# Pacing the row gathers of the destination-side segment sums against the matmul walk

A Trainium2 kernel in raw Bass, reviewed for correctness before it was run.

## The reference

~~~python
import numpy as np
import jax
import jax.numpy as jnp
def _softmax(x, axis=-1):
    return jax.nn.softmax(x, axis=axis)
def _gelu(x):
    return jax.nn.gelu(x, approximate=True)
def _silu(x):
    return jax.nn.silu(x)
def _sigmoid(x):
    return jax.nn.sigmoid(x)
def _layernorm(x, axis=-1, eps=1e-05):
    m = jnp.mean(x, axis=axis, keepdims=True)
    v = jnp.var(x, axis=axis, keepdims=True)
    return (x - m) / jnp.sqrt(v + eps)
def _scatter_add(tgt, idx, src, axis=0):
    return tgt.at[idx].add(src)
def _segment_sum(src, seg, n):
    return jax.ops.segment_sum(src, seg, n)
kernel_name = 'mk_gnn_preln_d4_gnn_r32_21708d'
def setup_inputs(seed: int=0):
    np.random.seed(seed)
    _w = jnp.asarray
    def _rec_inputs():
        import jax
        import jax.numpy as jnp
        _gk = jax.random.key(seed)
        x = -0.0005121 + 1.001 * jax.random.normal(jax.random.fold_in(_gk, 1), (50000, 64), jnp.float32)
        src = jax.random.randint(jax.random.fold_in(_gk, 2), (50000,), 0, 50000, jnp.int32)
        dst = jnp.minimum((50000 * jax.random.uniform(jax.random.fold_in(_gk, 3), (50000,)) ** 2.0).astype(jnp.int32), 49999)
        _o = jnp.argsort(dst, stable=True)
        src = src[_o]
        dst = dst[_o]
        edge_attr_64 = -5.3897e-05 + 0.999841 * jax.random.normal(jax.random.fold_in(_gk, 12), (50000, 64), jnp.float32)
        edge_type_64 = jax.random.randint(jax.random.fold_in(_gk, 14), (50000,), 0, 64, jnp.int32)
        return (x, src, dst, edge_attr_64, edge_type_64)
    x, src, dst, edge_attr_64, edge_type_64 = _rec_inputs()
    def _L0_gnn_setup():
        import jax, jax.numpy as jnp
        import numpy as np
        N_NODES = 50000
        N_EDGES = 12500
        DIM = 64
        HEADS = 4
        BN_EPS = 1e-05
        def glorot(key, shape, fan_in, fan_out):
            std = np.sqrt(6.0 / (fan_in + fan_out))
            return jax.random.uniform(key, shape, jnp.float32, -std, std)
        def segment_softmax(a, seg, num_segments):
            m = jax.ops.segment_max(a, seg, num_segments=num_segments)
            e = jnp.exp(a - m[seg])
            s = jax.ops.segment_sum(e, seg, num_segments=num_segments)
            return e / (s[seg] + 1e-16)
        key = jax.random.key(seed)
        ks = jax.random.split(key, 6)
        x = jax.random.normal(ks[0], (N_NODES, DIM), jnp.float32)
        edge_attr = jax.random.normal(ks[1], (N_EDGES, DIM), jnp.float32)
        edge_index = jax.random.randint(ks[2], (2, N_EDGES), 0, N_NODES, jnp.int64)
        W = glorot(ks[3], (2 * DIM, HEADS * DIM), 2 * DIM, HEADS * DIM)
        att = glorot(ks[4], (1, HEADS, 2 * DIM), 2 * DIM, 1)
        bias = jnp.zeros((DIM,), jnp.float32)
        bn_gamma = jnp.ones((HEADS,), jnp.float32)
        bn_beta = jnp.zeros((HEADS,), jnp.float32)
        return {'x': x, 'edge_attr': edge_attr, 'W': W, 'att': att, 'bias': bias, 'bn_gamma': bn_gamma, 'bn_beta': bn_beta, 'edge_index': edge_index}
    _L0_gnn_all = _L0_gnn_setup()
    _L0_gnn_in = {k: v for k, v in _L0_gnn_all.items() if k in ('W', 'att', 'bias', 'bn_gamma', 'bn_beta')}
    del _L0_gnn_all
    def _L1_gnn_setup():
        import jax, jax.numpy as jnp
        import numpy as np
        N_NODES = 50000
        N_EDGES = 25000
        D_FEAT = 64
        key = jax.random.key(seed)
        k1, k2, k3 = jax.random.split(key, 3)
        xs = jax.random.normal(k1, (N_NODES, D_FEAT), dtype=jnp.float32)
        src = jax.random.randint(k2, (N_EDGES,), 0, N_NODES, dtype=jnp.int32)
        dst = jax.random.randint(k3, (N_EDGES,), 0, N_NODES, dtype=jnp.int32)
        return {'xs': xs, 'src': src, 'dst': dst}
    _L1_gnn_all = _L1_gnn_setup()
    _L1_gnn_in = {k: v for k, v in _L1_gnn_all.items() if k in ()}
    del _L1_gnn_all
    def _L2_gnn_setup():
        import jax, jax.numpy as jnp
        import numpy as np
        N_NODES = 3125
        N_EDGES = 1250000
        EMBED_DIM = 64
        N_RELATIONS = 64
        key = jax.random.key(seed)
        k1, k2, k3, k4, k5, k6 = jax.random.split(key, 6)
        entity_emb = jax.random.normal(k1, (N_NODES, EMBED_DIM), dtype=jnp.float32)
        heads = jax.random.randint(k2, (N_EDGES,), 0, N_NODES)
        rels = jax.random.randint(k3, (N_EDGES,), 0, N_RELATIONS)
        tails = jax.random.randint(k4, (N_EDGES,), 0, N_NODES)
        rel_embed = 0.01 * jax.random.normal(k5, (N_RELATIONS, EMBED_DIM), dtype=jnp.float32)
        limit = float(np.sqrt(6.0 / (EMBED_DIM + EMBED_DIM)))
        W = jax.random.uniform(k6, (EMBED_DIM, EMBED_DIM), dtype=jnp.float32, minval=-limit, maxval=limit)
        return {'entity_emb': entity_emb, 'heads': heads, 'rels': rels, 'tails': tails, 'rel_embed': rel_embed, 'W': W}
    _L2_gnn_all = _L2_gnn_setup()
    _L2_gnn_in = {k: v for k, v in _L2_gnn_all.items() if k in ('rel_embed', 'W')}
    del _L2_gnn_all
    def _L3_gnn_setup():
        import jax, jax.numpy as jnp
        import numpy as np
        N_NODES = 3125
        N_EDGES = 50000
        IN_FEATS = 64
        OUT_FEATS = 64
        K_HOPS = 2
        key = jax.random.key(seed)
        k1, k2, k3, k4, k5, k6, k7 = jax.random.split(key, 7)
        feat = jax.random.normal(k1, (N_NODES, IN_FEATS), dtype=jnp.float32)
        src = jax.random.randint(k2, (N_EDGES,), 0, N_NODES, dtype=jnp.int64)
        dst = jax.random.randint(k3, (N_EDGES,), 0, N_NODES, dtype=jnp.int64)
        s = 1.0 / np.sqrt(IN_FEATS)
        W = jax.random.uniform(k4, (OUT_FEATS, IN_FEATS), jnp.float32, -s, s)
        b = jax.random.uniform(k5, (OUT_FEATS,), jnp.float32, -s, s)
        Wr = jax.random.uniform(k6, (OUT_FEATS, IN_FEATS), jnp.float32, -s, s)
        br = jax.random.uniform(k7, (OUT_FEATS,), jnp.float32, -s, s)
        return {'feat': feat, 'W': W, 'b': b, 'Wr': Wr, 'br': br, 'src': src, 'dst': dst}
    _L3_gnn_all = _L3_gnn_setup()
    _L3_gnn_in = {k: v for k, v in _L3_gnn_all.items() if k in ('W', 'b', 'Wr', 'br')}
    del _L3_gnn_all
    return {'x': x, 'src': src, 'dst': dst, 'edge_attr_64': edge_attr_64, 'edge_type_64': edge_type_64, 'L0_gnn_W': _L0_gnn_in['W'], 'L0_gnn_att': _L0_gnn_in['att'], 'L0_gnn_bias': _L0_gnn_in['bias'], 'L0_gnn_bn_gamma': _L0_gnn_in['bn_gamma'], 'L0_gnn_bn_beta': _L0_gnn_in['bn_beta'], 'L2_gnn_rel_embed': _L2_gnn_in['rel_embed'], 'L2_gnn_W': _L2_gnn_in['W'], 'L3_gnn_W': _L3_gnn_in['W'], 'L3_gnn_b': _L3_gnn_in['b'], 'L3_gnn_Wr': _L3_gnn_in['Wr'], 'L3_gnn_br': _L3_gnn_in['br']}
def reference(x, src, dst, edge_attr_64, edge_type_64, L0_gnn_W, L0_gnn_att, L0_gnn_bias, L0_gnn_bn_gamma, L0_gnn_bn_beta, L2_gnn_rel_embed, L2_gnn_W, L3_gnn_W, L3_gnn_b, L3_gnn_Wr, L3_gnn_br):
    import jax
    import jax.numpy as jnp
    def _L0_gnn_ref(x, edge_attr, W, att, bias, bn_gamma, bn_beta, edge_index):
        import jax, jax.numpy as jnp
        import numpy as np
        N_NODES = 50000
        N_EDGES = 12500
        DIM = 64
        HEADS = 4
        BN_EPS = 1e-05
        def glorot(key, shape, fan_in, fan_out):
            std = np.sqrt(6.0 / (fan_in + fan_out))
            return jax.random.uniform(key, shape, jnp.float32, -std, std)
        def segment_softmax(a, seg, num_segments):
            m = jax.ops.segment_max(a, seg, num_segments=num_segments)
            e = jnp.exp(a - m[seg])
            s = jax.ops.segment_sum(e, seg, num_segments=num_segments)
            return e / (s[seg] + 1e-16)
        act = jax.nn.softplus
        i, j = (edge_index[0], edge_index[1])
        x_i = x[i]
        x_j = x[j]
        out_i = act(jnp.concatenate([x_i, edge_attr], -1) @ W).reshape(-1, HEADS, DIM)
        out_j = act(jnp.concatenate([x_j, edge_attr], -1) @ W).reshape(-1, HEADS, DIM)
        alpha = act((jnp.concatenate([out_i, out_j], -1) * att).sum(-1))
        mu = alpha.mean(0)
        var = alpha.var(0)
        alpha = (alpha - mu) * jax.lax.rsqrt(var + BN_EPS) * bn_gamma + bn_beta
        alpha = act(alpha)
        alpha = segment_softmax(alpha, i, N_NODES)
        msg = out_j * alpha[:, :, None]
        aggr = jax.ops.segment_sum(msg, i, num_segments=N_NODES)
        out = aggr.mean(1) + bias
        return out
    def _L1_gnn_ref(xs, src, dst):
        import jax, jax.numpy as jnp
        import numpy as np
        N_NODES = 50000
        N_EDGES = 25000
        D_FEAT = 64
        gathered = xs[src]
        sums = jax.ops.segment_sum(gathered, dst, num_segments=N_NODES)
        counts = jax.ops.segment_sum(jnp.ones((src.shape[0],), dtype=xs.dtype), dst, num_segments=N_NODES)
        return sums / jnp.maximum(counts, 1.0)[:, None]
    def _L2_gnn_ref(entity_emb, heads, rels, tails, rel_embed, W):
        import jax, jax.numpy as jnp
        import numpy as np
        N_NODES = 3125
        N_EDGES = 1250000
        EMBED_DIM = 64
        N_RELATIONS = 64
        n, D = entity_emb.shape
        e_h = entity_emb[heads]
        e_t = entity_emb[tails]
        e_r = rel_embed[rels]
        gate = jnp.tanh(e_h + e_r)
        score = jnp.sum(e_t * gate, axis=-1)
        score = score - jax.lax.stop_gradient(jnp.max(score))
        exp_s = jnp.exp(score)
        s_sum = jax.ops.segment_sum(exp_s, heads, num_segments=n)
        attn = exp_s / (s_sum[heads] + 1e-10)
        agg = jax.ops.segment_sum(attn[:, None] * e_t, heads, num_segments=n)
        out = (entity_emb + agg) @ W.T
        return jax.nn.leaky_relu(out, negative_slope=0.2)
    def _L3_gnn_ref(feat, W, b, Wr, br, src, dst):
        import jax, jax.numpy as jnp
        import numpy as np
        N_NODES = 3125
        N_EDGES = 50000
        IN_FEATS = 64
        OUT_FEATS = 64
        K_HOPS = 2
        n = feat.shape[0]
        deg = jax.ops.segment_sum(jnp.ones_like(dst, dtype=feat.dtype), dst, num_segments=n)
        inv_sqrt = jnp.where(deg > 0, deg, 1.0) ** (-0.5)
        h = feat
        for _ in range(K_HOPS):
            h = h * inv_sqrt[:, None]
            msg = h[src]
            h = jax.ops.segment_sum(msg, dst, num_segments=n)
            h = h * inv_sqrt[:, None]
        out = h @ W.T + b
        out = out + feat @ Wr.T + br
        return out
    edge_index = jnp.stack([src, dst])
    h = jnp.maximum(_layernorm(x, axis=-1), 0.0)
    x = x + _L0_gnn_ref(h, edge_attr_64, L0_gnn_W, L0_gnn_att, L0_gnn_bias, L0_gnn_bn_gamma, L0_gnn_bn_beta, edge_index)
    h = jnp.maximum(_layernorm(x, axis=-1), 0.0)
    x = x + _L1_gnn_ref(h, src, dst)
    h = jnp.maximum(_layernorm(x, axis=-1), 0.0)
    x = x + _L2_gnn_ref(h, src, edge_type_64, dst, L2_gnn_rel_embed, L2_gnn_W)
    h = jnp.maximum(_layernorm(x, axis=-1), 0.0)
    x = x + _L3_gnn_ref(h, L3_gnn_W, L3_gnn_b, L3_gnn_Wr, L3_gnn_br, src, dst)
    return x
_drawn_inputs = setup_inputs
def setup_inputs(seed=0):
    import zlib
    import numpy as np
    out = dict(_drawn_inputs(seed))
    spreads = {'L0_gnn_bias': (0.0, 0.1), 'L0_gnn_bn_gamma': (1.0, 0.6), 'L0_gnn_bn_beta': (0.0, 2.0)}
    factors = {'L2_gnn_rel_embed': 45.608}
    for name, (base, spread) in spreads.items():
        noise = np.random.default_rng([zlib.crc32(name.encode()), seed]).standard_normal(out[name].shape)
        drawn = base * np.exp(spread * noise) if base else spread * noise
        out[name] = jnp.asarray(drawn.astype(out[name].dtype))
    for name, factor in factors.items():
        out[name] = (out[name] * factor).astype(out[name].dtype)
    return out
~~~

## The kernel before

This version passed the check below.

Parts that the change does not touch are left out, as marked.

~~~python
import concourse.bass as bass
from concourse import mybir
from contextlib import ExitStack
P = 128
D = 64
N = 50000
TILES = 392
NPAD = TILES * P
K = 4
CHUNK = K * P
CHUNKS = TILES // K
LAST_REAL = N - (CHUNKS - 1) * CHUNK
NS = {"first": 5, "l0": 5, "l2": 6}
OS = 6
GS = 4
LAG = 2
ROWS = 8
NCHUNKS = TILES // ROWS
SORT_N = 1 << 16
SORT_F = SORT_N // P
HEADS = 4
SPLIT = 32384
NEG_TOP = 0xFFFF - 0x80
POS_OFF = SPLIT - 0x80
BIG = 1e30
CLAMP = 30.0
LOG_TOP = 40.0
LN_EPS = 1e-5
SEGS = 32
SEG_LEN = NPAD // SEGS
STEPS = 2 * TILES
GROUPS = STEPS // 4
REGS = 20
RING = 16
WIDE = D + 1
ROOT_GUESS = float(0x1FBD1DF5)
EDGE, SRC, DST = range(3)
fp32 = mybir.dt.float32
bf16 = mybir.dt.bfloat16
i32 = mybir.dt.int32
u32 = mybir.dt.uint32
ALU = mybir.AluOpType
ACT = mybir.ActivationFunctionType
AX = mybir.AxisListType.X
def gnn_kernel(nc, x, rec, src, dst, ident, w0, att, bias0, gamma, beta, samehead,
               rel, w2, w3, b3, br3, out):
    ctx = ExitStack()
    def dram(name, shape, dt=fp32):
        return nc.dram_tensor(name, shape, dt, kind="Internal").ap()
    h0 = dram("h0", (NPAD, D))
# ... lines 51 to 59 left out
    same_src = dram("same_src", (SORT_N,))
    sp_j = dram("sp_j", (CHUNKS, P, K * HEADS * D))
    logits = dram("logits", (HEADS, NPAD))
    shares = dram("shares", (HEADS, NPAD))
    types_row = dram("types_row", (TILES, P))
    with ctx:
        def sb_in(c, name, shape, dt=fp32):
            return c.enter_context(nc.sbuf_tensor("sb_" + name, shape, dt))
        def ps_in(c, name, shape):
            return c.enter_context(nc.psum_tensor("ps_" + name, shape, fp32))
        def sem_in(c, name):
            return nc.alloc_semaphore(name=name)
        def sb(name, shape, dt=fp32):
            return sb_in(ctx, name, shape, dt)
        def sem(name):
            return ctx.enter_context(nc.semaphore(name))
        by_src = sb("by_src", [P, SORT_F, 3], i32)
        by_dst = sb("by_dst", [P, SORT_F], i32)
        type_of = sb("type_of", [P, TILES])
        inv_cnt = sb("inv_cnt", [P, TILES])
        inv_root = sb("inv_root", [P, TILES])
        near_key = [sb(f"near_key{a}", [P, STEPS]) for a in range(2)]
        step_table = [sb(f"step_table{a}", [1, GROUPS // 2 * REGS], i32) for a in range(2)]
        chunk_end = [sb(f"chunk_end{a}", [1, 64], i32) for a in range(2)]
        lane = sb("lane", [P, P])
        eye = sb("eye", [P, P])
        pid = sb("pid", [P, 1])
        minus_half = sb("minus_half", [P, ROWS])
        ready = sem("ready")
        node_stack = ExitStack()
        node = [sb_in(node_stack, f"node{a}", [P, SORT_F + 2]) for a in range(2)]
        def await_in_loop(eng, semaphore, value):
            eng.wait_ge(semaphore, value)
            eng.sem_inc(ready, 1)
        def fresh(m, slots):
            return isinstance(m, int) and m < slots
        def pipeline(eng, count, parts, slots=2, peel_last=False):
            most = max(lag for _, lag in parts)
            low = (most + 2 * slots - 1) // slots * slots
            high = (count - 1 if peel_last else count) // slots * slots
            def straight(n):
                for f, lag in parts:
                    m = n - lag
                    if 0 <= m < count:
                        f(m, m % slots, m // slots, m < slots)
            for n in range(low):
                straight(n)
            with eng.Fori(low // slots, high // slots) as i:
                for r in range(slots):
                    for f, lag in parts:
                        s = (r - lag) % slots
                        f(i * slots + (r - lag), s, i + (r - lag - s) // slots, False)
            for n in range(high, count + most):
                straight(n)
        def times(s, slots):
            return (CHUNKS - s + slots - 1) // slots
        def rows_of(table, m, width=None):
            return table.rearrange("(c p k) f -> p c (k f)", p=P, k=ROWS)[:, bass.ds(m, 1), :]
# ... lines 118 to 135 left out
        def node_pass(kind, x_in, x_new, h_new):
# ... lines 137 to 139 left out
            with ExitStack() as c:
# ... lines 141 to 328 left out
                if kind == "l2":
                    @block.tensor
                    def _(pe):
# ... lines 332 to 348 left out
                        def turn_h(m, s, h, first):
# ... lines 350 to 355 left out
                            ins.then_inc(fs["ht"], 1)
                        def last(m, s, h, first):
                            await_in_loop(pe, fs["htc"], m + 1)
                            if not fresh(m, 2):
# ... lines 360 to 373 left out
        FS = 6
        FRONT = 50
# ... lines 376 to 402 left out
        with ExitStack() as c:
# ... lines 404 to 436 left out
            FIRST_CROSS = 10
            TURNS = 2 * (17 - FIRST_CROSS)
            @block.sync
            def _(sp):
                sp.dma_start(raw[0][:, :], src.rearrange("(p f) -> p f", p=P)).then_inc(loaded, 16)
                sp.dma_start(raw[1][:, :], dst.rearrange("(p f) -> p f", p=P)).then_inc(loaded, 16)
                sp.dma_start(eye[:, :], ident).then_inc(loaded, 16)
                sp.dma_start(far[:, :], dst[0:NPAD].rearrange("(p t) -> p t", p=P)).then_inc(far_in, 16)
                hold(sp, 0, FRONT)
# ... lines 446 to 452 left out
            def _(dve):
# ... lines 454 to 461 left out
                dve.wait_ge(far_in, 16)
                v.tensor_scalar(far_parts[0][:, :], far[:, :], 7, 7, ALU.logical_shift_right, ALU.bitwise_and).then_inc(far_made, 1)
                v.tensor_scalar(far_parts[1][:, :], far[:, :], 127, 3, ALU.bitwise_and, ALU.logical_shift_left).then_inc(far_made, 1)
                v.tensor_scalar(far_parts[2][:, :], far[:, :], 0x1FC00, None, ALU.bitwise_and).then_inc(far_made, 1)
# ... lines 466 to 470 left out
                v.tensor_copy(pid[:, :], pidi[:, :]).then_inc(signed, 1)
                v.tensor_scalar(signs_t[:, 0:1], pidi[:, :], 1, None, ALU.logical_shift_right).then_inc(signed, 1)
                dve.wait_ge(signed, 2)
                v.tensor_tensor(signs_t[:, 1:2], pidi[:, :], signs_t[:, 0:1], ALU.bitwise_xor).then_inc(signed, 1)
# ... lines 475 to 505 left out
                for a in range(2):
                    after(a)
                    flip(a, 0, 1, 1, 0)
                    flip(a, 0, 1, 1, 1)
                def stage(a, bit, last):
                    s, t = key[a][at[a]], key[a][1 - at[a]]
                    sv = s[:, :].rearrange("p (g two s) -> p g two s", two=2, s=1 << bit)
# ... lines 513 to 573 left out
                for a in range(2):
                    after(a)
                    v.scalar_tensor_tensor(node[a][:, 1:SORT_F + 1], high[a][:, :], float(POS_OFF), work[a][:, :],
                                           ALU.add, ALU.add).then_inc(decoded[a], 1)
                def rows(a, to, of):
                    link(a, v.tensor_scalar(high_part[a][:, :], of, 7, 7, ALU.logical_shift_right, ALU.bitwise_and))
                    link(a, v.tensor_scalar(low_part[a][:, :], of, 127, 3, ALU.bitwise_and, ALU.logical_shift_left))
# ... lines 581 to 597 left out
            FINALS = [(0, load_f[0], by_src[:, :, EDGE], 2), (0, row_key, by_src[:, :, SRC], 2),
                      (1, load_f[1], by_dst[:, :], 2)]
            @block.tensor
            def _(pe):
# ... lines 602 to 607 left out
                for k in range(FIRST_CROSS, 17):
                    for half in range(2):
                        n = 2 * (k - FIRST_CROSS) + half
                        for a in range(2):
# ... lines 612 to 615 left out
                            for j in range(4):
                                piece = s[:, j * P:(j + 1) * P] if half == 0 else \
                                    s.rearrange("p (q j) -> p j q", j=4)[:, j, :]
                                ins = nc.tensor.transpose(turned[a][:, j, :], piece, eye[:, :])
                            ins.then_inc(back[a], 1)
                            at[a] = 1 - at[a]
                            at[a] = (at[a] + (k - 7 if half == 0 else 7 + 1)) % 2
                for n, (a, source, _, made) in enumerate(FINALS):
                    pe.wait_ge(decoded[a], made)
                    for j in range(4):
                        ins = nc.tensor.transpose(final[n][:, j, :], source[:, j * P:(j + 1) * P], eye[:, :])
                    ins.then_inc(final_t, 1)
            @block.scalar
# ... lines 629 to 648 left out
                for n, (_, _, target, _) in enumerate(FINALS):
                    act.wait_ge(final_t, n + 1)
                    nc.scalar.copy(target.rearrange("p (q j) -> p j q", j=4), final[n][:, :, :]).then_inc(final_c, 1)
                act.wait_ge(flags_out, 16)
        with ExitStack() as c:
            c.enter_context(nc.cleanup_on_exit())
            HALF = STEPS // 2
            step_i = sb_in(c, "step_i", [P, STEPS], i32)
            step_no = sb_in(c, "step_no", [P, STEPS])
            lane_i = sb_in(c, "lane_i", [P, P], i32)
            tile_i = sb_in(c, "tile_i", [P, 4], i32)
            tile_no = sb_in(c, "tile_no", [P, 4])
            last_i = [sb_in(c, f"last_i{a}", [P, 4], i32) for a in range(2)]
            last = [sb_in(c, f"last{a}", [P, 4]) for a in range(2)]
            bound = sb_in(c, "bound", [P, 1])
            past = [sb_in(c, f"past{a}", [P, STEPS]) for a in range(2)]
            edge_tile = [sb_in(c, f"edge_tile{a}", [P, STEPS]) for a in range(2)]
            node_tile = [sb_in(c, f"node_tile{a}", [P, STEPS]) for a in range(2)]
            picked = [[sb_in(c, f"picked{a}{j}", [P, STEPS]) for j in range(4)] for a in range(2)]
            below_end = [sb_in(c, f"below_end{a}", [P, STEPS]) for a in range(2)]
            ends = [sb_in(c, f"ends{a}", [P, 1]) for a in range(2)]
            all_ones = sb_in(c, "all_ones", [P, P])
            ei = [sb_in(c, f"ei{a}", [1, STEPS], i32) for a in range(2)]
            ni = [sb_in(c, f"ni{a}", [1, STEPS], i32) for a in range(2)]
            slot_i = [sb_in(c, f"slot_i{a}", [1, STEPS], i32) for a in range(2)]
            part_i = [sb_in(c, f"part_i{a}", [1, GROUPS // 2], i32) for a in range(2)]
            full_i = [sb_in(c, f"full_i{a}", [1, GROUPS // 2], i32) for a in range(2)]
            ps_tile = [ps_in(c, f"p_tile{a}", [P, 2, 512]) for a in range(2)]
            ps_key = [ps_in(c, f"p_key{a}", [P, 2, 512]) for a in range(2)]
            p_made = sem_in(c, "p_made")
            p_dve = [sem_in(c, f"p_dve{a}") for a in range(2)]
# ... lines 680 to 689 left out
            def _(pool):
                for a in range(2):
                    pool.memset(step_table[a][:, :], 0).then_inc(p_made, 1)
                pool.iota(tile_i[:, :], pattern=[[1, 4]], base=0, channel_multiplier=4).then_inc(p_made, 1)
                pool.iota(step_i[:, :], pattern=[[1, STEPS]], base=0, channel_multiplier=0).then_inc(p_made, 1)
                pool.iota(lane_i[:, :], pattern=[[1, P]], base=0, channel_multiplier=0).then_inc(p_made, 1)
                pool.memset(all_ones[:, :], 1.0).then_inc(p_made, 1)
                fetch(pool, FRONT, CHUNKS)
            @block.sync
            def _(sp):
                hold(sp, FRONT, CHUNKS + 3)
                for s in range(FS):
                    sp.wait_ge(held_out[s], 16 * times(s, FS))
            @block.vector
            def _(dve):
# ... lines 705 to 714 left out
                for a in sides:
                    after(a)
                    link(a, v.tensor_scalar(last_i[a][:, :], last_i[a][:, :], 7, None, ALU.logical_shift_right))
                dve.wait_ge(p_made, 5)
                link(0, v.tensor_copy(tile_no[:, :], tile_i[:, :]))
                link(0, v.tensor_copy(step_no[:, :], step_i[:, :]))
                link(0, v.tensor_scalar(bound[:, :], pid[:, :], float(ROWS), None, ALU.mult))
                v.tensor_copy(lane[:, :], lane_i[:, :])
                for a in sides:
                    after(a)
                    link(a, v.tensor_copy(last[a][:, :], last_i[a][:, :]))
                for a in sides:
                    after(0)
                    after(a)
                    link(a, v.tensor_tensor(last[a][:, :], last[a][:, :], tile_no[:, :], ALU.add))
                for a in sides:
                    after(a)
                    link(a, v.tensor_scalar(past[a][:, :], step_no[:, :], last[a][:, 0:1], None, ALU.is_gt))
                for j in range(1, 4):
                    for a in sides:
                        after(a)
                        ins = v.scalar_tensor_tensor(past[a][:, :], step_no[:, :], last[a][:, j:j + 1], past[a][:, :], ALU.is_gt, ALU.add)
                        if j < 3:
                            link(a, ins)
                        else:
                            ins.then_inc(p_past[a], 1)
                for a in sides:
                    dve.wait_ge(p_tile[a], 1)
                    tiles_now = ps_tile[a][:, :, 0:HALF]
                    for j in range(4):
                        v.tensor_scalar(picked[a][j][:, :].rearrange("p (h t) -> p h t", h=2), tiles_now, tile_no[:, j:j + 1], None,
                                        ALU.is_equal).then_inc(p_picked[a], 1)
                    link(a, v.tensor_copy(edge_tile[a][:, :].rearrange("p (h t) -> p h t", h=2), tiles_now))
                    after(a)
                    dve.sem_inc(p_taken[a], 1)
                for a in sides:
                    link(a, v.tensor_tensor(node_tile[a][:, :], step_no[:, :], edge_tile[a][:, :], ALU.subtract))
                for a in sides:
                    after(a)
                    link(a, v.tensor_scalar(below_end[a][:, :], node_tile[a][:, :], bound[:, 0:1], None, ALU.is_lt))
                    link(a, v.tensor_scalar(ei[a][:, :], edge_tile[a][0:1, :], float(TILES - 1), None, ALU.min))
                    link(a, v.tensor_copy(ni[a][:, :], node_tile[a][0:1, :]))
                for a in sides:
# ... lines 758 to 762 left out
                for a in sides:
                    link(a, v.tensor_scalar(tables[a][:, :, 0:8], of_group(ei[a]), float(WIDE), None, ALU.mult))
                    link(a, v.tensor_scalar(slot_i[a][:, :], ni[a][:, :], RING - 1, None, ALU.bitwise_and))
                    link(a, v.tensor_copy(part_i[a][:, :], of_group(ei[a])[:, :, 7]))
                    link(a, v.tensor_scalar(full_i[a][:, :], of_group(ni[a])[:, :, 7], 3, None, ALU.logical_shift_right))
                for a in sides:
                    after(a)
                    link(a, v.tensor_scalar(tables[a][:, :, 12:20], of_group(slot_i[a]), float(P), None, ALU.mult))
                    link(a, v.tensor_scalar(tables[a][:, :, 8], part_i[a][:, :], -1.0, float(TILES), ALU.mult, ALU.add))
                    link(a, v.tensor_scalar(tables[a][:, :, 9], full_i[a][:, :], -1.0, float(NCHUNKS), ALU.mult, ALU.add))
                for a in sides:
                    dve.wait_ge(p_key[a], 1)
                    for h in range(2):
                        link(a, v.scalar_tensor_tensor(near_key[a][:, (1 - h) * HALF:(2 - h) * HALF][:, ::-1],
                                                       node_tile[a][:, h * HALF:(h + 1) * HALF], float(P), ps_key[a][:, h, 0:HALF],
                                                       ALU.mult, ALU.subtract))
                for a in sides:
                    dve.wait_ge(p_turned[a], 1)
                    link(a, v.tensor_scalar(chunk_end[a][:, :], ps_tile[a][0:1, 0, 0:64], -1.0, float(STEPS), ALU.mult, ALU.add))
                for a in sides:
                    after(a)
            @block.tensor
            def _(pe):
                pe.wait_ge(p_made, 6)
                for a in range(2):
                    pe.wait_ge(p_past[a], 1)
                    for h in range(2):
                        ins = nc.tensor.matmul(ps_tile[a][:, h, 0:HALF], all_ones[:, :], past[a][:, h * HALF:(h + 1) * HALF],
                                               start=True, stop=True)
                    ins.then_inc(p_tile[a], 1)
                for a in range(2):
                    for j in range(4):
                        pe.wait_ge(p_picked[a], j + 1)
                        for h in range(2):
                            ins = nc.tensor.matmul(ps_key[a][:, h, 0:HALF], node[a][:, 1 + j * P:1 + (j + 1) * P],
                                                   picked[a][j][:, h * HALF:(h + 1) * HALF], start=(j == 0), stop=(j == 3))
                    ins.then_inc(p_key[a], 1)
                for a in range(2):
                    pe.wait_ge(p_ends[a], 1)
                    pe.wait_ge(p_taken[a], 1)
                    nc.tensor.transpose(ps_tile[a][0:1, 0, 0:P], ends[a][:, 0:1], eye[:, :]).then_inc(p_turned[a], 1)
        front_stack.close()
        node_stack.close()
        with ExitStack() as c:
            c.enter_context(nc.cleanup_on_exit())
            cat = [sb_in(c, f"cat{s}", [P, K, 3 * D + 2]) for s in range(GS)]
            ends_row = [sb_in(c, f"ends_row{s}", [P, 4, K], i32) for s in range(GS)]
            xsrc = sb_in(c, "xsrc", [P, CHUNK])
            xdst = [sb_in(c, f"xdst{s}", [P, CHUNK]) for s in range(GS)]
            expd = [sb_in(c, f"expd{q}", [P, K, HEADS * D]) for q in range(2)]
            logd = [sb_in(c, f"logd{q}", [P, K, HEADS * D]) for q in range(2)]
            soft = [sb_in(c, f"soft{s}", [P, K, HEADS * D]) for s in range(GS)]
            both = [sb_in(c, f"both{s}", [P, 2, K, HEADS * D]) for s in range(GS)]
            alpha = [sb_in(c, f"alpha{u}", [P, K * HEADS]) for u in range(2)]
            lrow = [sb_in(c, f"lrow{s}", [K * HEADS, P]) for s in range(GS)]
            w_side = [sb_in(c, f"w_side{q}", [P, HEADS * D]) for q in range(2)]
# ... lines 819 to 843 left out
            def _(sp):
# ... lines 845 to 853 left out
                def store_row(m, s, h, first):
                    await_in_loop(sp, a_lrow, m + 1)
                    sp.dma_start(logits[:, bass.ds(m * CHUNK, CHUNK)].rearrange("h (k p) -> k h p", k=K), lrow[s][:, :]).then_inc(lg_out[s], 16)
                pipeline(sp, CHUNKS, [(store, 0), (store_row, 2)], GS)
                for s in range(GS):
                    await_in_loop(sp, sp_out[s], 16 * times(s, GS))
# ... lines 860 to 875 left out
            def _(pe):
# ... lines 877 to 896 left out
                def logit(m, s, h, first):
                    await_in_loop(pe, a_alpha, m + 1)
                    if not fresh(m, 1):
                        await_in_loop(pe, a_lrow, m)
                    nc.tensor.transpose(ps_logit[:, :], alpha[s % 2][:, :], eye[:, :]).then_inc(a_logit, 1)
                pipeline(pe, CHUNKS, [(project(0), 1), (turn(0), 0), (project(1), 2), (turn(1), 1), (logit, 4)], GS)
            @block.scalar
# ... lines 904 to 934 left out
            def _(dve):
# ... lines 936 to 955 left out
                def logit_of(m, s, h, first):
# ... lines 957 to 960 left out
                    v.tensor_reduce(alpha[s % 2][:, :], both[s][:, :, :, :].rearrange("p q k (h f) -> p (k h) q f", h=HEADS),
                                    mybir.AxisListType.XY, ALU.add).then_inc(a_alpha, 1)
                def rows(m, s, h, first):
                    dve.wait_ge(rec_in[s], h * (32 * K) + 32 * K)
# ... lines 965 to 967 left out
                    r = ends_row[s]
                    v.tensor_scalar(r[:, 0, :], of, 7, 7, ALU.logical_shift_right, ALU.bitwise_and).then_inc(a_rows, 1)
                    v.tensor_scalar(r[:, 1, :], of, 127, 3, ALU.bitwise_and, ALU.logical_shift_left).then_inc(a_rows, 1)
                    dve.wait_ge(a_rows, m * 5 + 2)
                    v.tensor_tensor(r[:, 0, :], r[:, 0, :], r[:, 1, :], ALU.bitwise_or).then_inc(a_rows, 1)
                    v.tensor_scalar(r[:, 3, :], of, 0x1FC00, None, ALU.bitwise_and).then_inc(a_rows, 1)
                    dve.wait_ge(a_rows, m * 5 + 4)
                    v.tensor_tensor(r[:, 2, :], r[:, 0, :], r[:, 3, :], ALU.bitwise_or).then_inc(a_rows, 1)
# ... lines 976 to 981 left out
        with ExitStack() as c:
            c.enter_context(nc.cleanup_on_exit())
            QUARTER = TILES // 4
# ... lines 985 to 1015 left out
            PADS = N - (SEGS - 1) * SEG_LEN
# ... lines 1017 to 1042 left out
            def _(pe):
# ... lines 1044 to 1052 left out
                for n in range(4):
                    pe.wait_ge(m_to_pe, 2 * n + 3)
                    nc.tensor.transpose(ps_r[:, 0:P], col[:, 8:9], eye[:, :])
                    nc.tensor.transpose(ps_r[:, P:2 * P], col[:, 9:10], eye[:, :]).then_inc(m_from_pe, 1)
                    pe.wait_ge(m_to_pe, 2 * n + 4)
                    nc.tensor.matmul(ps_b[:, n:n + 1], row[:, 3, :], one[:, :], start=True, stop=True).then_inc(m_from_pe, 1)
# ... lines 1059 to 1084 left out
            def _(dve):
# ... lines 1086 to 1123 left out
                def scan(o, keep, add, op1, n, reverse):
# ... lines 1125 to 1132 left out
                    for h in range(HEADS):
# ... lines 1134 to 1136 left out
                        op(v.tensor_tensor_scan(stretches(2, 0, SEGS), stretches(1, 0, SEGS), stretches(0, 0, SEGS), 0.0, ALU.mult, op1))
                        to, of = ((0, SEGS - 1), (1, SEGS)) if reverse else ((1, SEGS), (0, SEGS - 1))
                        op(v.tensor_copy(stretches(3, *to, r=False), stretches(2, *of, r=False)))
                    to_pe()
                    op(v.tensor_copy(col[:, 10:11], ps_b[:, n:n + 1]))
# ... lines 1142 to 1154 left out
                op(v.scalar_tensor_tensor(z[:, :], s3[:, :], 1.0 / HEADS, s2[:, :], ALU.mult, ALU.mult))
                dve.sem_inc(m_done, 1)
        def sum_by(side, name, table=None, kept=None):
            width = D if name in ("msg", "hop0", "hop1") else WIDE
            normed = name in ("msg", "mean")
            HB = 4
            XS = 4
            LANDS = LAG + 2
            with ExitStack() as c:
# ... lines 1164 to 1169 left out
                if name == "msg":
                    SJ = 3
                    sj = [sb_in(c, f"sj{s}", [P, K, HEADS, D]) for s in range(SJ)]
                    pair = [sb_in(c, f"pair{u}", [P, K, 2, D]) for u in range(2)]
                    bias_b = sb_in(c, "bias_b", [P, D])
                    s_sj = [sem_in(c, f"s_sj{s}") for s in range(SJ)]
                    s_bias = sem_in(c, "s_bias")
                    s_share = sem_in(c, "s_share")
                    s_pair = sem_in(c, "s_pair")
                    s_empty = sem_in(c, "s_empty")
                ring = ps_in(c, f"ring_{name}", [P, RING, P])
                s_blank = sem_in(c, f"{name}_blank")
                s_in = [sem_in(c, f"{name}_in{s}") for s in range(LANDS)]
                s_landed = sem_in(c, f"{name}_landed")
                s_dist = sem_in(c, f"{name}_dist")
                s_hot = sem_in(c, f"{name}_hot")
                s_step = sem_in(c, f"{name}_step")
                s_clear = sem_in(c, f"{name}_clear")
                s_ob = sem_in(c, f"{name}_ob")
                s_ob_out = [sem_in(c, f"{name}_ob_out{s}") for s in range(XS)]
                if name in ("mean", "att", "hop1"):
                    x_in = [sb_in(c, f"x_in_{name}{s}", [P, ROWS, D]) for s in range(XS)]
                if name == "msg":
                    x_in = ob
                if name in ("msg", "mean", "att", "hop1"):
                    s_x_in = [sem_in(c, f"x_in_{name}{s}") for s in range(XS)]
                if name == "att":
                    edge = sb_in(c, "y_edge", [P, 1])
                    top = sb_in(c, "y_top", [P, 2])
                    top_row = sb_in(c, "y_top_row", [1, 4])
                    ones_row = sb_in(c, "y_ones_row", [1, P])
                    floor = sb_in(c, "y_floor", [P, 1])
                    den = [sb_in(c, f"y_den{u}", [P, 2, ROWS]) for u in range(2)]
# ... lines 1203 to 1222 left out
                if name == "mean":
                    part = [sb_in(c, f"x_part{u}_{name}", [P, 2 * ROWS, 6]) for u in range(2)]
                    tiny = {n: sb_in(c, f"x_{n}_{name}", [P, 2 * ROWS]) for n in
                            ("gap", "sum", "both", "mu", "gap2", "dev", "var", "ra", "ta", "sa", "rb", "tb", "sb", "rc", "tc", "sc", "rstd")}
                    half_bits = sb_in(c, f"x_half_bits_{name}", [P, 2 * ROWS], i32)
                    guess = sb_in(c, f"x_guess_{name}", [P, 2 * ROWS], i32)
# ... lines 1229 to 1232 left out
                def _(pool):
# ... lines 1234 to 1240 left out
                    if name == "msg":
                        def load_rows(n):
                            pool.dma_start(sj[n % SJ][:, :, :, :].rearrange("p k h f -> p (k h f)"), sp_j[CHUNKS - 1 - n]).then_inc(s_sj[n % SJ], 16)
                        for n in range(SJ):
                            load_rows(n)
                        for n in range(CHUNKS + 2):
                            if n < CHUNKS:
                                m = CHUNKS - 1 - n
                                pool.wait_ge(s_sj[n % SJ], 16 * (n // SJ + 1))
                                now = sj[n % SJ][:, :, :, :].rearrange("p k h f -> p (k h) f")
                                pool.tensor_tensor(now, now, share[:, m * K:(m + 1) * K, :].rearrange("p k (h o) -> p (k h) o", o=1)
                                                   .to_broadcast([P, K * HEADS, D]), ALU.mult).then_inc(s_share, 1)
                            if 0 <= n - 1 < CHUNKS:
                                o = n - 1
                                pool.wait_ge(s_share, o + 1)
                                if o >= 2:
                                    pool.wait_ge(s_landed, (o - 1) * K)
                                pool.tensor_tensor(pair[o % 2][:, :, :, :], sj[o % SJ][:, :, 0:2, :], sj[o % SJ][:, :, 2:4, :],
                                                   ALU.add).then_inc(s_pair, 1)
                            if 0 <= n - 2 < CHUNKS:
                                o = n - 2
                                m = CHUNKS - 1 - o
                                pool.wait_ge(s_pair, o + 1)
                                pool.tensor_tensor(rows[:, m * K:(m + 1) * K, 0:D], pair[o % 2][:, :, 0, :], pair[o % 2][:, :, 1, :],
                                                   ALU.add).then_inc(s_landed, K)
                            if 0 <= n - 1 and n - 1 + SJ < CHUNKS:
                                pool.wait_ge(s_pair, n)
                                load_rows(n - 1 + SJ)
                        return
                    def landed(n):
                        pool.wait_ge(s_in[n % LANDS], 16 * (n // LANDS + 1))
                        pool.sem_inc(s_landed, 1)
                    for n in range(TILES):
                        t = TILES - 1 - n
                        pool.indirect_dma_start(rows[:, t, 0:D], None, table,
                                                bass.IndirectOffsetOnAxis(by_dst[:, t:t + 1], 0)).then_inc(s_in[n % LANDS], 16)
                        if n >= LAG:
                            landed(n - LAG)
                    for n in range(TILES - LAG, TILES):
                        landed(n)
                @block.scalar
                def _(act):
                    def apart(g, s, h, first):
                        if not fresh(g, 2):
                            act.wait_ge(s_hot, g - 1)
                        for k in range(4):
                            ins = nc.scalar.activation(dist[s % 2][:, k, :], lane[:, :], ACT.Abs, bias=near_key[side][:, bass.ds(g * 4 + k, 1)])
                        ins.then_inc(s_dist, 1)
                    def match(g, s, h, first):
                        act.wait_ge(s_dist, g + 1)
# ... lines 1291 to 1298 left out
                        act.wait_ge(s_h, NCHUNKS)
                        nc.scalar.activation(inv_root[:, :], inv_cnt[:, :], ACT.Sqrt).then_inc(s_root, 1)
                @block.tensor
                def _(pe):
                    pe.wait_ge(s_blank, 2 if name == "mean" else 1)
                    for b in range(RING // 4):
                        ins = nc.tensor.matmul(ring[:, 4 * b:4 * b + 4, :].rearrange("p a f -> p (a f)"), blank[:, 0:P], blank[:, :],
                                               start=True, stop=True)
                    ins.then_inc(s_empty if name == "msg" else s_clear, 2)
                    if name == "att":
                        pe.wait_ge(s_top, 2)
                        nc.tensor.transpose(ps_top[0:1, 0:P], top[:, 1:2], eye[:, :]).then_inc(s_row, 1)
                        pe.wait_ge(s_edge, 2)
                        pe.wait_ge(s_power, 1)
                        nc.tensor.matmul(ps_top[:, 256:257], ones_row[:, :], top_row[:, 1:2], start=True, stop=True).then_inc(s_row, 1)
                    flat = rows[:, :, :].rearrange("p t f -> p (t f)")
                    slots = ring[:, :, :].rearrange("p a f -> p (a f)")
                    def read(g, lo, hi):
                        _, at = nc.values_load_multi_w_load_instructions(
                            step_table[side][0:1, bass.ds(g * REGS + lo, hi - lo)], engines=(mybir.EngineType.PE,), min_val=0,
                            max_val=TILES * WIDE, skip_runtime_bounds_check_because="the plan bounds each entry")
                        return at
                    def step(g, s, h, first):
                        at = read(g, 0, 12)
                        to = read(g, 12, 20)
                        if kept is None:
                            await_in_loop(pe, s_landed, nc.s_assert_within(at[8], 1, TILES))
                        await_in_loop(pe, s_clear, nc.s_assert_within(at[9], 1, NCHUNKS))
                        await_in_loop(pe, s_hot, g * 2 + 2)
                        for k in range(8):
                            of = nc.s_assert_within(at[k], 0, (TILES - 1) * WIDE, skip_runtime_bounds_check_because="a tile's place")
                            slot = nc.s_assert_within(to[k], 0, (RING - 1) * P, skip_runtime_bounds_check_because="a slot's place")
                            nc.tensor.matmul(slots[:, bass.ds(slot, width)], hot[2 * s + k // 4][:, k % 4, :], flat[:, bass.ds(of, width)],
                                             start=False, stop=False, skip_group_check=True).then_inc(s_step, 1)
                    pipeline(pe, GROUPS // 2, [(step, 0)], HB // 2)
                @block.vector
                def _(dve):
                    v.memset(blank[:, :], 0.0).then_inc(s_blank, 1)
                    ends = {}
                    def complete(m):
                        if m % 4 == 3 or m == NCHUNKS - 1:
                            _, four = nc.values_load_multi_w_load_instructions(
                                chunk_end[side][0:1, m - m % 4:m - m % 4 + 4], engines=(mybir.EngineType.DVE,), min_val=0, max_val=STEPS,
                                skip_runtime_bounds_check_because="a count of steps")
                            ends.update({m - m % 4 + i: e for i, e in enumerate(four)})
                        await_in_loop(dve, s_step, nc.s_assert_within(ends[m], 1, STEPS))
                    def sums(m):
                        return ring[:, m % 2 * ROWS:(m % 2 + 1) * ROWS, :]
# ... lines 1347 to 1569 left out
        with ExitStack() as c:
            c.enter_context(nc.cleanup_on_exit())
            HS = 6
# ... lines 1573 to 1580 left out
            LANDS = LAG + 2
# ... lines 1582 to 1604 left out
            def _(pool):
# ... lines 1606 to 1609 left out
                for m in range(CHUNKS):
                    if m >= HS:
                        pool.wait_ge(b_pre, m + 1 - HS)
                    for end, of in ((hs[m % HS], SRC), (kept, DST)):
                        for t in range(m * K, (m + 1) * K):
                            pool.indirect_dma_start(end[:, t % K if of == SRC else t, 0:D], None, h2,
                                                    bass.IndirectOffsetOnAxis(by_src[:, t, of:of + 1], 0)).then_inc(b_in[n % LANDS], 16)
                            if n >= LAG:
                                landed(n - LAG)
# ... lines 1619 to 1637 left out
            def _(dve):
# ... lines 1639 to 1656 left out
                pipeline(dve, CHUNKS, [(types, 0), (gated, 1), (weigh, 2)], HS)
                dve.wait_ge(b_row, CHUNKS)
            @block.scalar
            def _(act):
# ... lines 1661 to 1674 left out
def _layouts(a):
# ... lines 1676 to 1694 left out
    return {
# ... lines 1696 to 1698 left out
        "gamma": np.tile(np.asarray(a["L0_gnn_bn_gamma"]), SEGS)[:, None],
        "beta": np.tile(np.asarray(a["L0_gnn_bn_beta"]), SEGS)[:, None],
# ... lines 1701 to 1704 left out
def kernel(**inputs):
# ... lines 1706 to 1711 left out
    for name, a in _layouts(inputs).items():
        a = _np.ascontiguousarray(a)
        arrays[f"in_{name}_dram"] = a
        args.append(nc.dram_tensor(f"in_{name}_dram", a.shape, _mybir.dt.from_np(a.dtype), kind="ExternalInput").ap())
    out = nc.dram_tensor("out_dram", (NPAD, D), _mybir.dt.float32, kind="ExternalOutput").ap()
# ... lines 1717 to 1720 left out
~~~

## The change

The destination-sorted sums gather 392 tiles of rows with indirect DMAs that used to be issued as fast as the Pool queue allowed. The change keeps the gather a bounded distance ahead of the matmuls that consume it, with `PACE = 3` chunks of four tiles. The planning phase turns each chunk's last step into a group count and stores it in a small `pace` row. The tensor engine counts its groups on a new semaphore `s_walk`, and Pool loads the count for a chunk two above and waits for it before gathering the next four tiles.

~~~diff
--- before.py
+++ after.py
@@ -31,8 +31,9 @@
 STEPS = 2 * TILES
 GROUPS = STEPS // 4
 REGS = 20
 RING = 16
+PACE = 3
 WIDE = D + 1
 ROOT_GUESS = float(0x1FBD1DF5)
 EDGE, SRC, DST = range(3)
 fp32 = mybir.dt.float32
@@ -80,8 +81,9 @@
         inv_root = sb("inv_root", [P, TILES])
         near_key = [sb(f"near_key{a}", [P, STEPS]) for a in range(2)]
         step_table = [sb(f"step_table{a}", [1, GROUPS // 2 * REGS], i32) for a in range(2)]
         chunk_end = [sb(f"chunk_end{a}", [1, 64], i32) for a in range(2)]
+        pace = sb("pace", [1, P], i32)
         lane = sb("lane", [P, P])
         eye = sb("eye", [P, P])
         pid = sb("pid", [P, 1])
         minus_half = sb("minus_half", [P, ROWS])
@@ -660,8 +662,9 @@
             tile_no = sb_in(c, "tile_no", [P, 4])
             last_i = [sb_in(c, f"last_i{a}", [P, 4], i32) for a in range(2)]
             last = [sb_in(c, f"last{a}", [P, 4]) for a in range(2)]
             bound = sb_in(c, "bound", [P, 1])
+            pace_parts = [sb_in(c, f"pace_part{n}", [1, P], i32) for n in range(2)]
             past = [sb_in(c, f"past{a}", [P, STEPS]) for a in range(2)]
             edge_tile = [sb_in(c, f"edge_tile{a}", [P, STEPS]) for a in range(2)]
             node_tile = [sb_in(c, f"node_tile{a}", [P, STEPS]) for a in range(2)]
             picked = [[sb_in(c, f"picked{a}{j}", [P, STEPS]) for j in range(4)] for a in range(2)]
@@ -778,8 +781,13 @@
                                                        ALU.mult, ALU.subtract))
                 for a in sides:
                     dve.wait_ge(p_turned[a], 1)
                     link(a, v.tensor_scalar(chunk_end[a][:, :], ps_tile[a][0:1, 0, 0:64], -1.0, float(STEPS), ALU.mult, ALU.add))
+                link(1, v.tensor_scalar(pace_parts[0][:, :], ps_tile[1][0:1, 1, 0:P], -1.0, float(STEPS - 1), ALU.mult, ALU.add))
+                after(1)
+                link(1, v.tensor_scalar(pace_parts[1][:, 0:CHUNKS], pace_parts[0][:, 0:CHUNKS], 3, None, ALU.logical_shift_right))
+                after(1)
+                link(1, v.tensor_scalar(pace[:, 0:CHUNKS], pace_parts[1][:, 0:CHUNKS], 1.0, 1.0, ALU.mult, ALU.add))
                 for a in sides:
                     after(a)
             @block.tensor
             def _(pe):
@@ -799,8 +807,10 @@
                     ins.then_inc(p_key[a], 1)
                 for a in range(2):
                     pe.wait_ge(p_ends[a], 1)
                     pe.wait_ge(p_taken[a], 1)
+                    if a == 1:
+                        nc.tensor.transpose(ps_tile[a][0:1, 1, 0:P], last[a][:, 3:4], eye[:, :])
                     nc.tensor.transpose(ps_tile[a][0:1, 0, 0:P], ends[a][:, 0:1], eye[:, :]).then_inc(p_turned[a], 1)
         front_stack.close()
         node_stack.close()
         with ExitStack() as c:
@@ -1183,8 +1193,9 @@
                 s_landed = sem_in(c, f"{name}_landed")
                 s_dist = sem_in(c, f"{name}_dist")
                 s_hot = sem_in(c, f"{name}_hot")
                 s_step = sem_in(c, f"{name}_step")
+                s_walk = sem_in(c, f"{name}_walk")
                 s_clear = sem_in(c, f"{name}_clear")
                 s_ob = sem_in(c, f"{name}_ob")
                 s_ob_out = [sem_in(c, f"{name}_ob_out{s}") for s in range(XS)]
                 if name in ("mean", "att", "hop1"):
@@ -1269,10 +1280,19 @@
                         return
                     def landed(n):
                         pool.wait_ge(s_in[n % LANDS], 16 * (n // LANDS + 1))
                         pool.sem_inc(s_landed, 1)
+                    four = {}
                     for n in range(TILES):
                         t = TILES - 1 - n
+                        below = t // 4 + PACE - 1
+                        if t % 4 == 3 and below < CHUNKS - 1:
+                            if below // 4 not in four:
+                                _, now = nc.values_load_multi_w_load_instructions(
+                                    pace[0:1, below // 4 * 4:below // 4 * 4 + 4], engines=(mybir.EngineType.Pool,), min_val=1,
+                                    max_val=STEPS // 8 + 1, skip_runtime_bounds_check_because="a count of groups")
+                                four = {below // 4: now}
+                            await_in_loop(pool, s_walk, nc.s_assert_within(four[below // 4][below % 4], 1, STEPS // 8 + 1))
                         pool.indirect_dma_start(rows[:, t, 0:D], None, table,
                                                 bass.IndirectOffsetOnAxis(by_dst[:, t:t + 1], 0)).then_inc(s_in[n % LANDS], 16)
                         if n >= LAG:
                             landed(n - LAG)
@@ -1310,8 +1330,9 @@
                         nc.tensor.transpose(ps_top[0:1, 0:P], top[:, 1:2], eye[:, :]).then_inc(s_row, 1)
                         pe.wait_ge(s_edge, 2)
                         pe.wait_ge(s_power, 1)
                         nc.tensor.matmul(ps_top[:, 256:257], ones_row[:, :], top_row[:, 1:2], start=True, stop=True).then_inc(s_row, 1)
+                    pe.sem_inc(s_walk, 1)
                     flat = rows[:, :, :].rearrange("p t f -> p (t f)")
                     slots = ring[:, :, :].rearrange("p a f -> p (a f)")
                     def read(g, lo, hi):
                         _, at = nc.values_load_multi_w_load_instructions(
@@ -1324,8 +1345,9 @@
                         if kept is None:
                             await_in_loop(pe, s_landed, nc.s_assert_within(at[8], 1, TILES))
                         await_in_loop(pe, s_clear, nc.s_assert_within(at[9], 1, NCHUNKS))
                         await_in_loop(pe, s_hot, g * 2 + 2)
+                        pe.sem_inc(s_walk, 1)
                         for k in range(8):
                             of = nc.s_assert_within(at[k], 0, (TILES - 1) * WIDE, skip_runtime_bounds_check_because="a tile's place")
                             slot = nc.s_assert_within(to[k], 0, (RING - 1) * P, skip_runtime_bounds_check_because="a slot's place")
                             nc.tensor.matmul(slots[:, bass.ds(slot, width)], hot[2 * s + k // 4][:, k % 4, :], flat[:, bass.ds(of, width)],
~~~

## The check

The check is the build for the chip, then a run in the instruction-level simulator with its race detector on. The run must end, and the outputs must be finite and agree with the reference within bounds. The ways it can end:

A. it passes
B. a data race: two accesses to the same memory (SBUF, PSUM or DRAM) that nothing orders, a PSUM bank conflict among them
C. a semaphore race: a wait that different increments can meet, or an increment or clear that is not ordered with a wait and can change what the wait sees
D. deadlock or hang: instructions wait on each other for ever, whether the build finds the cycle, the simulator stops, or the run times out
E. NaN or inf turns up in an output or on the way
F. wrong values: finite, but they differ from the reference by more than the check allows
G. a read of memory that was never written or still holds another tile's data, or an access out of bounds
H. the build refuses the kernel: no space, an operand or instruction that the hardware rules do not allow, or a check of the builder such as low-precision accumulation
I. the chip stops the program with an error

## The review, before the run

**Deadlock between Pool and PE (highest risk).** PE waits for `s_landed`, and Pool now waits for `s_walk`.
- At `t = 4c+3` Pool waits for `pace[c+2] = ((783 - last[4(c+2)+3]) >> 3) + 1 = g + 1`.
- `s_walk` is 1 after the prologue, and step k raises it to k+2. The wait is therefore met once step g-1 has passed its own waits.
- The steps of group g-1 all lie above `last[4c+11]`, so their edge tiles are at least 4c+12. PE needs `s_landed` of at most 392-4c-12 = 380-4c.
- Pool has issued 388-4c gathers by then and, with `LAG = 2`, reported 386-4c. That leaves six tiles of slack for every c.
- If g is 0, the prologue increment suffices.
- The other waits in `step`, on `s_clear` and `s_hot`, are fed by Vector and Scalar. Nothing visible makes them depend on later gathers.

**Counts.** `pipeline(pe, GROUPS // 2, ...)` runs 98 steps: two straight, then 48 loop trips of two. `s_walk` ends at 99. The largest wait is at `below = 2`: `last[11]` is at least 11, so the value is at most 97. The declared range of 1 to 99 holds. Thresholds grow as t falls. In `msg` and `att` the semaphore has no waiter. PE is its only incrementer.

**PSUM bank 1 of `ps_tile[1]`.** Vector reads the matmul result there for `picked` and `edge_tile`, then does `after(a)` and `dve.sem_inc(p_taken[a], 1)`. PE waits for `p_taken[a]` before the new transpose. Vector's read follows `dve.wait_ge(p_turned[a], 1)`. That increment sits on the later transpose, and the Trainium skill's TensorE page says matmuls complete in program order. Safe.

**`last[1]` read by PE.** Its final write is linked and awaited before `past`, and PE has waited for `p_past[1]`. Safe unless the five omitted lines rewrite `last`, which seems unlikely.

**Layout and numerics.** `tile_i` is 4p+j, so column 3 on partition p is tile 4p+3, the top tile of chunk p. All values are small integers and exact in fp32. The shift and the integer multiply-add copy existing forms. Each of the three stages is separated by `after(1)`, and the closing `after(a)` covers `pace`. Entries above chunk 97 can be negative before the shift, but both later stages stop at `CHUNKS`.

**Side.** `pace` is built for side 1, the destination order. The gathers use `by_dst`, and `mean` and the hops sum by destination.

**Data hazards.** `rows` holds all tiles, so pacing guards no buffer reuse. An inexact pace would cost time, not correctness. `s_landed` still protects the reads.

**Least trusted place.** Pool loads `pace[0:1, below // 4 * 4:below // 4 * 4 + 4]`.
- The first `below` that passes the test is 96 (t = 379), so the load covers entries 96 to 99.
- Only `pace[:, 0:CHUNKS]`, entries 0 to 97, is ever written. Entries 98 and 99 hold the simulator's fill.
- The two values go into registers that no wait uses: 97 and above fail `below < CHUNKS - 1`. The load skips its runtime bounds check, and `s_assert_within` touches only the chosen value.
- The load is an integer one, so a NaN pattern should not propagate. It fails only if the simulator refuses a register load from unwritten bytes. `chunk_end` avoids this question by filling all 64 entries.

**Space and registers.** The change adds 512 bytes per partition throughout, 1 KiB in the planning phase and one semaphore per sum. Pool loads 25 groups of four registers per sum and keeps at most two groups. Vector already keeps 52 such values per sum.

Chances: A 71, B 2, C 4, D 5, E 1, F 1, G 11, H 4, I 1.
Forecast: A.

## The result

The version read memory that it had not written, or went out of bounds.

~~~text
RuntimeError: Attempt to read data for sbuf tensor sb_pace (id: 17) accessed memory that's partially uninitialized
~~~

## The repair

A later version passed the same check. Against the failing version:

~~~diff
--- before.py
+++ after.py
@@ -778,21 +778,21 @@
                     for h in range(2):
                         link(a, v.scalar_tensor_tensor(near_key[a][:, (1 - h) * HALF:(2 - h) * HALF][:, ::-1],
                                                        node_tile[a][:, h * HALF:(h + 1) * HALF], float(P), ps_key[a][:, h, 0:HALF],
                                                        ALU.mult, ALU.subtract))
                 for a in sides:
                     dve.wait_ge(p_turned[a], 1)
                     link(a, v.tensor_scalar(chunk_end[a][:, :], ps_tile[a][0:1, 0, 0:64], -1.0, float(STEPS), ALU.mult, ALU.add))
                 link(1, v.tensor_scalar(pace_parts[0][:, :], ps_tile[1][0:1, 1, 0:P], -1.0, float(STEPS - 1), ALU.mult, ALU.add))
                 after(1)
-                link(1, v.tensor_scalar(pace_parts[1][:, 0:CHUNKS], pace_parts[0][:, 0:CHUNKS], 3, None, ALU.logical_shift_right))
+                link(1, v.tensor_scalar(pace_parts[1][:, :], pace_parts[0][:, :], 3, None, ALU.logical_shift_right))
                 after(1)
-                link(1, v.tensor_scalar(pace[:, 0:CHUNKS], pace_parts[1][:, 0:CHUNKS], 1.0, 1.0, ALU.mult, ALU.add))
+                link(1, v.tensor_scalar(pace[:, :], pace_parts[1][:, :], 1.0, 1.0, ALU.mult, ALU.add))
                 for a in sides:
                     after(a)
             @block.tensor
             def _(pe):
                 pe.wait_ge(p_made, 6)
                 for a in range(2):
                     pe.wait_ge(p_past[a], 1)
                     for h in range(2):
                         ins = nc.tensor.matmul(ps_tile[a][:, h, 0:HALF], all_ones[:, :], past[a][:, h * HALF:(h + 1) * HALF],
@@ -1282,20 +1282,20 @@
                         pool.wait_ge(s_in[n % LANDS], 16 * (n // LANDS + 1))
                         pool.sem_inc(s_landed, 1)
                     four = {}
                     for n in range(TILES):
                         t = TILES - 1 - n
                         below = t // 4 + PACE - 1
                         if t % 4 == 3 and below < CHUNKS - 1:
                             if below // 4 not in four:
                                 _, now = nc.values_load_multi_w_load_instructions(
-                                    pace[0:1, below // 4 * 4:below // 4 * 4 + 4], engines=(mybir.EngineType.Pool,), min_val=1,
-                                    max_val=STEPS // 8 + 1, skip_runtime_bounds_check_because="a count of groups")
+                                    pace[0:1, below // 4 * 4:below // 4 * 4 + 4], engines=(mybir.EngineType.Pool,), min_val=0,
+                                    max_val=STEPS, skip_runtime_bounds_check_because="a count of groups")
                                 four = {below // 4: now}
                             await_in_loop(pool, s_walk, nc.s_assert_within(four[below // 4][below % 4], 1, STEPS // 8 + 1))
                         pool.indirect_dma_start(rows[:, t, 0:D], None, table,
                                                 bass.IndirectOffsetOnAxis(by_dst[:, t:t + 1], 0)).then_inc(s_in[n % LANDS], 16)
                         if n >= LAG:
                             landed(n - LAG)
                     for n in range(TILES - LAG, TILES):
                         landed(n)
                 @block.scalar
~~~

## Which parts matter

Each of these was run through the same check:

- only the part of the repair at lines 1291 to 1292 (from `pace[0:1, below // 4 * 4:below // 4 * 4 + 4], engines=(mybir.EngineTyp`) of the failing version: read memory that it had not written, or went out of bounds, as before

## Why

The fault is a mismatch between the width written into `pace` and the width read from it. The row is allocated by `pace = sb("pace", [1, P], i32)`, which is 128 entries. The only line that writes it is `link(1, v.tensor_scalar(pace[:, 0:CHUNKS], pace_parts[1][:, 0:CHUNKS], 1.0, 1.0, ALU.mult, ALU.add))`. `CHUNKS` is 392 // 4 = 98, so entries 0 to 97 are written and entries 98 to 127 never are.

Pool reads in aligned groups of four: `pace[0:1, below // 4 * 4:below // 4 * 4 + 4]`. Its loop counts t down from 391 and tests at t % 4 == 3, with `below = t // 4 + PACE - 1`.
- At t = 391, 387 and 383 the value is 99, 98 and 97. None passes `below < CHUNKS - 1`, which is `below < 97`.
- At t = 379, which is n = 12, `below` is 94 + 2 = 96 and passes.
- No group has been loaded yet, so Pool loads entries 96 to 99.

Entries 96 and 97 are written and 98 and 99 are not. That matches "partially uninitialized" for `sb_pace`. 98 is not a multiple of four, so the top group overhangs by two. All later groups end at entry 95 or below and are fully written, so this is the only bad load in each sum that gathers with indirect DMAs.

The wait takes only `four[below // 4][below % 4]`, which for `below` = 96 is the first of the four registers. Entries 97 to 99 are never picked. The simulator objects to the load itself, before any value is used.

In the repair, the two Vector lines carry the cure. The second now writes `pace[:, :]`. The first must change with it, because `pace_parts[1]` was also written only over `0:CHUNKS`, and widening only the last line would read unwritten bytes of `pace_parts[1]`. The source of the first line, `pace_parts[0][:, :]`, was already written over its full width from a 128-column transpose.

The other part changes `min_val=1` and `max_val=STEPS // 8 + 1` to `min_val=0` and `max_val=STEPS`. Run alone, it failed as before, so it does not remove the fault. It only states a wider range for the four registers, of which two now come from chunks past the last. The tight range of the value in use stays in `s_assert_within(..., 1, STEPS // 8 + 1)`.

The repair does remove the read of unwritten bytes. It does not change any value that a wait uses: entries 98 and 99 are now defined but still mean nothing, and nothing consumes them. Loading only entries 96 and 97 in the top group should cure it too (not run).

The evidence leaves some things open. The two Vector lines were not run without the range change, so whether the wider range is needed is unsettled. What entries 98 and 99 hold depends on sorted keys prepared in lines left out. Which of the sums reached the load first is not shown either.

## On a chip

Probably only the checker objects: on a chip the two extra registers would take whatever bytes lie there, and no wait uses them. This rests on the code, where only `four[below // 4][below % 4]` with `below` at most 96 is consumed; no chip run is shown.

## The review in hindsight

The review found the cause and chose another letter. Under "Least trusted place" it worked out that the first load covers entries 96 to 99 and that only 0 to 97 are written, which is the fault to the entry.

What went wrong is the weight given to "The load is an integer one, so a NaN pattern should not propagate. It fails only if the simulator refuses a register load from unwritten bytes." It weighed the case by whether the garbage would be used, and gave G 11. The condition it named is the one that came true; it showed no evidence that such a refusal was unlikely. The simulator checked the bytes at the read, and the unused registers did not help.

The code held a pointer the review itself noted. `chunk_end` is loaded by the same four-wide call, with its top group at 48 to 51 for 49 chunks, and all 64 of its entries are written. A working precedent that fills past its count is a reason to rate the departure from it as the likely failure.

One side remark is also too strong: "An inexact pace would cost time, not correctness." A pace that is too large could make Pool wait for groups that PE cannot reach without further gathers.

## What to carry to other kernels

When a table is read in fixed groups, round the written length up to the group size and compare it with the last group's end; 98 entries read by fours need 100. The simulator refuses a register load that touches unwritten bytes even when the registers are never used, so the question is what the load covers, not what the program consumes. When widening the final write, widen every intermediate that feeds it too. Changing the declared range of the load did nothing for the unwritten bytes here, as the partial run showed.
